# A change to a kernel

A Trainium2 kernel in raw Bass. Each change is traced through the code before it is run; then its result is given, and at the end why.

## The inputs

From the reference program:

~~~python
kernel_name = 'mk_adj_seq_d1_adj_128_027991'
_drawn_inputs = setup_inputs
def setup_inputs(seed: int = 0):
    np.random.seed(seed)
    _w = jnp.asarray
    def _rec_inputs():
        import jax
        import jax.numpy as jnp
        _gk = jax.random.key(seed)
        x = -0.003407 + 1.001 * jax.random.normal(jax.random.fold_in(_gk, 1), (3327, 128), jnp.float32)
        _a = jax.random.bernoulli(jax.random.fold_in(_gk, 2), 0.00120228, (3327, 3327))
        adj = _a.astype(jnp.int32)
        return x, adj
    x, adj = _rec_inputs()
    def _L0_gnn_setup():
        import jax, jax.numpy as jnp
        import numpy as np
        LAYER_IDX = 2
        T = 5
        K = 2
        EXP_DILATION = False
        QUANTILES = (0.25, 0.5, 0.75)
        SELF_RATIO = 0.5
        USE_SELF = True
        RESIDUAL = True
        key = jax.random.key(seed)
        kx, ka, kw = jax.random.split(key, 3)
        N, D = (1024, 128)
        x = jax.random.normal(kx, (N, D), dtype=jnp.float32)
        A = (jax.random.uniform(ka, (N, N)) < 0.05).astype(jnp.int32)
        W = jax.random.normal(kw, (D, D), dtype=jnp.float32) / np.sqrt(D).astype(np.float32)
        b = jnp.zeros((D,), dtype=jnp.float32)
        return {'x': x, 'A': A, 'W': W, 'b': b}
    _L0_gnn_all = _L0_gnn_setup()
    _L0_gnn_in = {k: v for k, v in _L0_gnn_all.items() if k in ('W', 'b', )}
    del _L0_gnn_all
    return {
        "x": x,
        "adj": adj,
        "L0_gnn_W": _L0_gnn_in["W"],
        "L0_gnn_b": _L0_gnn_in["b"],
    }
def setup_inputs(seed=0):
    import zlib
    import numpy as np
    out = dict(_drawn_inputs(seed))
    spreads = {'L0_gnn_b': (0.0, 0.1)}
    factors = {}
    for name, (base, spread) in spreads.items():
        noise = np.random.default_rng([zlib.crc32(name.encode()), seed]).standard_normal(out[name].shape)
        drawn = base * np.exp(spread * noise) if base else spread * noise
        out[name] = jnp.asarray(drawn.astype(out[name].dtype))
    for name, factor in factors.items():
        out[name] = (out[name] * factor).astype(out[name].dtype)
    return out
~~~

## The kernel

This version passes the check below. Parts that the changes do not touch are left out, as marked.

~~~python
from contextlib import ExitStack
import concourse.bass as bass
import numpy as np
from concourse import mybir
F32 = mybir.dt.float32
BF16 = mybir.dt.bfloat16
I32 = mybir.dt.int32
U32 = mybir.dt.uint32
ALU = mybir.AluOpType
ACT = mybir.ActivationFunctionType
AX = mybir.AxisListType
P = 128
D = 128
NT = 26
NP = NT * P
BLOCKS = ((0, 3), (3, 6), (6, 9), (9, 12), (12, 15), (15, 18), (18, 22), (22, 26))
COUNT_FIRST = (7, 12, 14, 18, 19)
NB = len(BLOCKS)
PAIRS = 3
ALONE = 2 * PAIRS
LAST = NB - 1
HALF = 64
OUT_OF_CLASS = 512
SPACE = 32
RING = 6
IN_FLIGHT = 3
STRIPS = 4
SW = NP // STRIPS
HW = SW // 2
QW = SW // 4
QSTEP = 256
ID_BITS = 10
KEYS = 8
MID = 16
LASTCODE = (1 << (ID_BITS + STRIPS - 1)) + (1 << ID_BITS) - 1
TABLE = LASTCODE + 1 - (1 << ID_BITS)
DUMMY = NP
NDUMMY = NB * P + MID
ROWS = DUMMY + NDUMMY
BIG = float(np.finfo(np.float32).max)
THIRD_HALF = float(np.float32(0.5) * np.float32(1.0 / 3.0))
UNIT = float(1 << ID_BITS)
WARM = 12
WARM_LATE = 3
WIDE = 4
EARLY = BLOCKS[3][1]
def block_of(t):
    return next(b for b, (first, end) in enumerate(BLOCKS) if first <= t < end)
def last_tile(b):
    return BLOCKS[b][1] - 1
def rows_of(b):
    return (BLOCKS[b][1] - BLOCKS[b][0]) * P
def build(nc, N, x_table, xT_in, adj, wT_in, b, flag_rows, out):
    with ExitStack() as ctx:
        def sb(name, shape, dt):
            return ctx.enter_context(nc.sbuf_tensor(name, shape, dt))
        def psum(name, shape, dt=F32):
            return ctx.enter_context(nc.psum_tensor(name, shape, dt))
        def sem(name):
            return ctx.enter_context(nc.semaphore(name))
        adj_ring = [sb(f"adj{i}", [P, NP], I32) for i in range(RING)]
        sq_ring = [sb(f"sq{i}", [P, NP], BF16) for i in range(RING)]
        xT = sb("xT", [P, NP], F32)
        wT = sb("wT", [P, D], F32)
# ... lines 65 to 71 left out
        ones_bf = sb("ones_bf", [P, P], BF16)
        ones_f = sb("ones_f", [P, P], F32)
        before, whole = [sb("before", [P, P], BF16)[:]], [sb("whole", [P, P], BF16)[:]]
# ... lines 75 to 97 left out
        rec = sb("rec", [P, NB, 35], F32)
# ... lines 99 to 116 left out
        valid = sb("valid", [P, NB], F32)
# ... lines 118 to 152 left out
        mbad = sb("mbad", [MID, 1], F32)
# ... lines 154 to 166 left out
        bad = sb("bad", [P, NB + 2 * NT], F32)
        bad_t = sb("bad_t", [P, 2, NB], F32)
        places = sb("places", [P, NT, 2], F32)
        negative = sb("negative", [P, 2 * NT], F32)
        slow_sum = sb("slow_sum", [P, 1], F32)
        slow_n = sb("slow_n", [P, 1], I32)
        over_i = sb("over_i", [P, NT], I32)
# ... lines 174 to 191 left out
        def place_of(t):
            return ps_class[t % 2][:, t // 2, :]
        a_row = adj_ring[0]
        nbr = adj_ring[1][:].bitcast(F32)
# ... lines 196 to 199 left out
        def late_at(b):
            return late_pairs[:, b - 2, :] if b < 4 else late_spots[:, b - 4, 0:rows_of(b)]
        ps_w = [[psum(f"ps_w{i}{h}", [P, 512]) for h in range(2)] for i in range(2)]
        ps_place = psum("ps_place", [P, 512])
        ps_out = [psum(f"ps_out{i}", [P, 512]) for i in range(2)]
        ps_comb = psum("ps_comb", [P, 512])
        ps_class = [bank[:, 0:NT].rearrange("p (t c) -> p t c", c=2) for bank in (ps_place, ps_out[1])]
        ps_mid = ps_w[0][0][:, 0:NB]
        ps_mT = ps_w[0][0][:, 256:512]
        ps_mrec = ps_w[0][1][0:MID, 0:35]
        ps_my = ps_w[0][1][0:MID, 128:128 + D]
        ps_slow = ps_place[:, 96:97]
        ps_mkeys = ps_place[:, 64:64 + MID]
        ps_mn = ps_w[0][1][:, 256:256 + 5 * MID].rearrange("p (q m) -> p q m", m=MID)
        s_const = sem("pool_constants_ready")
        s_vconst = sem("vector_constants_ready")
        s_pool_step = sem("pool_step")
        s_step = sem("vector_step")
        s_bzero = sem("bias_rows_cleared")
        s_w_in = sem("weights_loaded")
        s_b_in = sem("bias_column_loaded")
        s_xT = sem("xT_loaded")
        s_xT_late = sem("xT_end_loaded")
        s_adj = [sem(f"adj_loaded{i}") for i in range(RING)]
        s_sq = sem("adj_squared")
        s_kept = sem("places_kept")
        s_class = sem("rows_classed")
        s_place = sem("places_counted")
        s_hot = sem("hot_ready")
        s_w = sem("words_filled")
        s_wread = sem("words_read")
# ... lines 231 to 254 left out
        s_comb = sem("comb_ready")
# ... lines 256 to 268 left out
        s_slps = sem("slow_count_in_psum")
# ... lines 270 to 277 left out
        s_slsum = sem("slow_summed")
        s_sln = sem("slow_count_ready")
# ... lines 280 to 290 left out
        def _(sp):
            def load(t):
                if t >= RING:
                    sp.wait_ge(s_sq, t - RING + 1)
                if t >= IN_FLIGHT:
                    u = t - IN_FLIGHT
                    sp.wait_ge(s_adj[u % RING], 16 * (u // RING + 1))
                sp.dma_start(adj_ring[t % RING][:], adj[t * P:(t + 1) * P, :]).then_inc(s_adj[t % RING], 16)
            def write_out(u):
                first, end = BLOCKS[u]
                sp.wait_ge(s_res, u + 1)
                sp.dma_start(out[first * P:end * P, :].rearrange("(t p) d -> p t d", p=P),
                             res[u % 2][:, 0:end - first, :]).then_inc(s_out[u], 16)
            for t in range(NT):
                load(t)
            sp.dma_start(xT[:, 0:EARLY * P], xT_in[:, 0:EARLY * P]).then_inc(s_xT, 16)
            sp.dma_start(xT[:, EARLY * P:NP], xT_in[:, EARLY * P:NP]).then_inc(s_xT_late, 16)
            sp.dma_start(b_col[:], b.rearrange("(d a) -> d a", a=1)).then_inc(s_b_in, 16)
            for u in range(LAST):
                write_out(u)
            for h in range(2):
                at = (BLOCKS[LAST][0] + 2 * h) * P
                if h == 0:
                    sp.wait_ge(s_res, LAST + 1)
                else:
                    sp.wait_ge(s_res_late, 1)
                sp.dma_start(out[at:at + 2 * P, :].rearrange("(t p) d -> p t d", p=P),
                             res[LAST % 2][:, 2 * h:2 * h + 2, :]).then_inc(s_out[LAST], 16)
            sp.wait_ge(s_sln, 1)
            n_slow = sp.value_load(slow_n[0:1, 0:1], min_val=0, max_val=N)
            with sp.If(n_slow > 0):
                for u in range(LAST):
                    sp.wait_ge(s_out[u], 16)
                sp.wait_ge(s_out[LAST], 32)
                sp.wait_ge(s_scat, 16)
                sp.dma_start(flag_rows[0:NP].rearrange("(t p) -> p t", p=P), over_i[:],
                             allow_slow_non_contiguous=True).then_inc(s_slsc, 16)
                sp.wait_ge(s_slbad, 16 * (NB + 1))
                sp.dma_start(slow_row, flag_rows[0:N].rearrange("(a n) -> a n", a=1)).then_inc(s_slin, 16)
                sp.wait_ge(s_slin, 16)
                with sp.Fori(0, N) as r:
                    is_slow = sp.value_load(slow_row[0:1, bass.ds(r, 1)], min_val=0, max_val=1)
                    with sp.If(is_slow > 0):
                        sp.dma_start(a_row[:, 0:N], adj[bass.ds(r, 1), 0:N].broadcast_to([P, N])).then_inc(s_ra, 16)
# ... lines 335 to 345 left out
        def _(pool):
            steps = [0]
            def step(ins):
                steps[0] += 1
                ins.then_inc(s_pool_step, 1)
                pool.wait_ge(s_pool_step, steps[0])
            def numbers(ap, pattern, base, by_partition):
                return nc.gpsimd.iota(ap, pattern, base=base, channel_multiplier=by_partition,
                                      allow_small_or_imprecise_dtypes=True)
# ... lines 355 to 409 left out
            def gather(slots, indices, k, landed):
                nc.gpsimd.indirect_dma_start(
                    slots[:, k, :], None, x_table, bass.IndirectOffsetOnAxis(ap=indices[:, k:k + 1], axis=0),
                    bounds_check=TABLE - 1, oob_is_err=False).then_inc(landed, 16)
            def gather_pair(j):
                pool.wait_ge(s_idx_a, j + 1)
                for k in range(4):
                    gather(gath_a, idx_a, k, s_gath_a)
                pool.wait_ge(s_idx_b, j + 1)
                if j >= 2:
                    pool.wait_ge(s_pads, j - 1)
                for k in range(KEYS):
                    gather(gath_b[j % 2], idx_b[j % 2], k, s_gath_b[j % 2])
            def gather_alone(i):
                pool.wait_ge(s_idx_s, i + 1)
                for k in range(KEYS):
                    gather(gath_s[i], idx_s[i], k, s_gath_s[i])
            for j in range(PAIRS):
                gather_pair(j)
            gather_alone(0)
            gather_alone(1)
            pool.wait_ge(s_midx, 1)
            pool.wait_ge(s_mpads, 1)
            for u in range(2):
                gather(mgath, midx, u, s_mgath)
            for b in range(LAST):
                pool.wait_ge(s_out[b], 16)
            pool.wait_ge(s_mrow, 1)
            pool.wait_ge(s_my, 1)
            nc.gpsimd.indirect_dma_start(
                out, bass.IndirectOffsetOnAxis(ap=mrow[:], axis=0), my[:], None,
                bounds_check=ROWS - 1, oob_is_err=True, compute_op=ALU.add).then_inc(s_scat, 16)
            pool.wait_ge(s_sln, 1)
            n_slow = pool.value_load(slow_n[0:1, 0:1], min_val=0, max_val=N)
            with pool.If(n_slow > 0):
                pool.wait_ge(s_slsc, 16)
                pool.wait_ge(s_slidx, 1)
                flags = flag_rows.rearrange("(r a) -> r a", a=1)
                for c in range(NB + 1):
                    n = P if c < NB else MID
                    nc.gpsimd.indirect_dma_start(
                        flags, bass.IndirectOffsetOnAxis(ap=flag_idx[0:n, c:c + 1], axis=0), ones_i[0:n, :], None,
                        bounds_check=ROWS - 1, oob_is_err=True).then_inc(s_slbad, 16)
                pool.wait_ge(s_slbad, 16 * (NB + 1))
        @block.scalar
        def _(act):
            def square(t):
                act.wait_ge(s_adj[t % RING], 16 * (t // RING + 1))
                if t >= RING:
                    act.wait_ge(s_w, t - RING + 1)
                with nc.allow_low_precision(reason="sums up to 256 are whole in bf16, larger ones stay large"):
                    nc.scalar.activation(sq_ring[t % RING][:], adj_ring[t % RING][:], ACT.Square,
                                         accum_out=meta[:, t, 0:1]).then_inc(s_sq, 1)
            def class_rows(t):
                act.wait_ge(s_sq, t + 1)
                b = block_of(t)
                n = meta[:, t, 0:1]
                six = b % 2 if b < ALONE else 0
                if b < ALONE:
                    nc.scalar.activation(classes[:, t, 1 - six:2 - six], n, ACT.Sign, bias=edges[:, 1:2])
                nc.scalar.activation(classes[:, t, six:six + 1], n, ACT.Sign, bias=edges[:, 0:1]).then_inc(s_class, 1)
            def write_pads(j):
                act.wait_ge(s_first, j - 1)
                nc.scalar.activation(gath_b[j % 2][:, KEYS - 2:KEYS, :], pads[:], ACT.Copy).then_inc(s_pads, 1)
            def comb_copy(b):
                n = rows_of(b)
                act.wait_ge(s_combps, b + 1)
                if b >= 2:
                    act.wait_ge(s_outps, b - 1)
                nc.scalar.activation(comb[b % 2][:, 0:n], ps_comb[:, 0:n], ACT.Copy).then_inc(s_comb, 1)
            def out_copy(b):
                n = rows_of(b) // P
                act.wait_ge(s_outps, b + 1)
                if b >= 2:
                    act.wait_ge(s_out[b - 2], 16)
                nc.scalar.activation(res[b % 2][:, 0:n, :], ps_out[b % 2][:, 0:n * D].rearrange("p (t d) -> p t d", d=D),
                                     ACT.Copy).then_inc(s_res, 1)
            def find_spots(b):
                at = late_at(b)
                act.wait_ge(s_rows, b // 2 + 1 if b < ALONE else b - PAIRS + 1)
                nc.scalar.activation(at, row_nos[:, 0:rows_of(b)], ACT.Square, bias=row_use[:, b:b + 1],
                                     scale=-1.0).then_inc(s_near, 1)
                act.wait_ge(s_near, b - 1)
                nc.scalar.activation(at, at, ACT.Relu, bias=ones_f[:, 0:1], scale=-1.0).then_inc(s_spots_late, 1)
            nc.scalar.dma_start(wT[:], wT_in).then_inc(s_w_in, 16)
            act.wait_ge(s_bzero, 1)
            for k in range(3):
                nc.scalar.dma_start(b_rows[k * SPACE:k * SPACE + 1, :], b.rearrange("(a d) -> a d", a=1)
                                    ).then_inc(s_w_in, 16)
            for t in range(NT):
                square(t)
                if t == 0:
                    act.wait_ge(s_const, 1)
                class_rows(t)
                if t == 8:
                    act.wait_ge(s_vconst, 1)
                    for u in range(2):
                        last = nc.scalar.activation(mgath[:, u, :], mid_pads[:], ACT.Copy)
                    last.then_inc(s_mpads, 1)
                if t == 16:
                    write_pads(2)
                if t == 19:
                    comb_copy(0)
            act.wait_ge(s_sq, 22)
            find_spots(2)
            find_spots(3)
            find_spots(4)
            find_spots(5)
            find_spots(6)
            act.wait_ge(s_hot, NT)
            for k in range(2):
                last = nc.scalar.activation(places[:, k:NT:2, :], ps_class[k], ACT.Copy)
            last.then_inc(s_kept, 1)
            comb_copy(1)
            out_copy(0)
            out_copy(1)
            act.wait_ge(s_mrec, 1)
            nc.scalar.activation(mrec[:], ps_mrec, ACT.Copy)
            nc.scalar.activation(mwords[:], ps_mrec[:, 3:35], ACT.Copy, scale=UNIT).then_inc(s_mcopy, 1)
            comb_copy(2)
            out_copy(2)
            comb_copy(3)
            find_spots(7)
            out_copy(3)
            comb_copy(4)
            out_copy(4)
            comb_copy(5)
            out_copy(5)
            act.wait_ge(s_mlast, 1)
            nc.scalar.activation(mspots[:], row_nos[0:MID, :], ACT.Square, bias=mlast[:, 2:3],
                                 scale=-1.0).then_inc(s_mnear, 1)
            act.wait_ge(s_mnear, 1)
            nc.scalar.activation(mspots[:], mspots[:], ACT.Relu, bias=ones_f[0:MID, 0:1],
                                 scale=-1.0).then_inc(s_mspots, 1)
            comb_copy(6)
            out_copy(6)
            act.wait_ge(s_mT, 1)
            for sign in range(2):
                for u in range(2):
                    last = nc.scalar.activation(
                        mval[:, sign, :, u * 8:u * 8 + 8],
                        ps_mT[:, u * P:(u + 1) * P].rearrange("p (m s) -> p m s", s=8), ACT.Copy,
                        scale=-1.0 if sign else 1.0)
            last.then_inc(s_mval, 1)
            act.wait_ge(s_myps, 1)
            nc.scalar.activation(my[:], ps_my, ACT.Copy).then_inc(s_my, 1)
            act.wait_ge(s_combps, NB)
            nc.scalar.activation(comb[LAST % 2][:, 0:2 * P], ps_comb[:, 0:2 * P], ACT.Copy).then_inc(s_comb, 1)
            act.wait_ge(s_outps, LAST + 1)
            act.wait_ge(s_out[LAST - 2], 16)
            nc.scalar.activation(res[LAST % 2][:, 0:2, :], ps_out[1][:, 0:2 * D].rearrange("p (t d) -> p t d", d=D),
                                 ACT.Copy).then_inc(s_res, 1)
        @block.tensor
        def _(pe):
            def count_places(t):
                pe.wait_ge(s_class, t + 1)
                b = block_of(t)
                first = BLOCKS[b][0]
                at = place_of(t)
                nc.tensor.matmul(at, level_row, level[:, t, :], start=True, stop=False, skip_group_check=True)
                for u in range(first, t + 1):
                    up = before if u == t else whole
                    if b < ALONE:
                        six = b % 2
                        nc.tensor.matmul(at, up[0], classes[:, u, :], start=False, stop=False, skip_group_check=True)
                        last = nc.tensor.matmul(at[:, six:six + 1], up[1], classes[:, u, 1 - six:2 - six],
                                                start=False, stop=(u == t), skip_group_check=True)
                    else:
                        last = nc.tensor.matmul(at[:, 0:1], up[0], classes[:, u, 0:1], start=False, stop=(u == t),
                                                skip_group_check=True)
                last.then_inc(s_place, 1)
            def number_words(b):
                if b >= 2:
                    pe.wait_ge(s_wread, b - 1)
                for h in range(2):
                    part = slice(h * HW, (h + 1) * HW)
                    nc.tensor.matmul(ps_w[b % 2][h][:, 0:HW], unit_rows[:], word_no[:, part],
                                     start=True, stop=False, skip_group_check=True)
            def fill_words(t):
                b = block_of(t)
                end = t == last_tile(b)
                pe.wait_ge(s_hot, t + 1)
                for s in range(STRIPS):
                    for h in range(2):
                        first = s * SW + h * HW
                        last = nc.tensor.matmul(ps_w[b % 2][h][:, 0:HW], hot[t % 3][:, s, :],
                                                sq_ring[t % RING][:, first:first + HW], start=False,
                                                stop=end and s == STRIPS - 1, skip_group_check=True)
                    if s == 0:
                        nc.tensor.matmul(ps_w[b % 2][0][:, HW:HW + 3], hot[t % 3][:, 0, :], meta[:, t, :],
                                         start=False, stop=end, skip_group_check=True)
                last.then_inc(s_w, 1)
            def count_mid():
                pe.wait_ge(s_midsum, 1)
                nc.tensor.matmul(ps_mid, before[0], is_mid[:], start=True, stop=False, skip_group_check=True)
                nc.tensor.matmul(ps_mid[:, 1:NB], whole[0], mid_sum[:, 0:NB - 1], start=False, stop=True,
                                 skip_group_check=True).then_inc(s_mplace, 1)
            def collect_mid():
                pe.wait_ge(s_mhot, 1)
                for b in range(NB):
                    last = nc.tensor.matmul(ps_mrec, hot_mid[:, b, :], rec[:, b, :], start=(b == 0), stop=(b == NB - 1))
                last.then_inc(s_mrec, 1)
            def turn(b):
                pe.wait_ge(s_agg_a, b // 2 + 1)
                pe.wait_ge(s_agg_b, b // 2 + 1)
                if b < 2:
                    pe.wait_ge(s_spots, b + 1)
                    at = spots[b][:]
                else:
                    pe.wait_ge(s_spots_late, b - 1)
                    at = late_at(b)
                if b >= 1:
                    pe.wait_ge(s_comb, b)
                nc.tensor.matmul(ps_comb[:, 0:rows_of(b)], agg[:, b, :], at, start=True, stop=True).then_inc(s_combps, 1)
            def own_part(b):
                first, end = BLOCKS[b]
# ... lines 626 to 632 left out
                if b == 1:
                    pe.wait_ge(s_kept, 1)
                if b >= 2:
                    pe.wait_ge(s_res, b - 1)
# ... lines 637 to 640 left out
                for t in range(first, end):
                    nc.tensor.matmul(bank[:, (t - first) * D:(t - first + 1) * D], xT[:, t * P:(t + 1) * P], w_dense[:],
                                     start=False, stop=False, skip_group_check=True)
            def listed_part(b):
                first, end = BLOCKS[b]
                pe.wait_ge(s_comb, b + 1)
                for t in range(end - first):
                    last = nc.tensor.matmul(ps_out[b % 2][:, t * D:(t + 1) * D], comb[b % 2][:, t * P:(t + 1) * P],
                                            w_pool[:], start=False, stop=True, skip_group_check=True)
                last.then_inc(s_outps, 1)
            last_first, last_end = BLOCKS[LAST]
            def last_bank(t):
                return ps_out[1 - t // 2][:, t % 2 * D:t % 2 * D + D]
            def own_part_last():
                pe.wait_ge(s_res, LAST)
                for h in range(2):
                    nc.tensor.matmul(ps_out[1 - h][:, 0:2 * D], ones_bf[0:3 * SPACE, :],
                                     b_parts[:, 0:2, :].rearrange("p t d -> p (t d)"), start=True, stop=False,
                                     skip_group_check=True)
                for t in range(WIDE):
                    nc.tensor.matmul(last_bank(t), xT[:, (last_first + t) * P:(last_first + t + 1) * P], w_dense[:],
                                     start=False, stop=False, skip_group_check=True)
            def keep_busy(n):
                for _ in range(n):
                    nc.tensor.matmul(ps_w[1][1][:, 0:HW], ones_bf[:], sq_ring[0][:, 0:HW], start=True, stop=True)
            def turn_alone():
                pe.wait_ge(s_spots_late, ALONE - 1)
                pe.wait_ge(s_comb, ALONE)
                for k, part in enumerate((order[:, 1, :], pick[:, 0, :], pick[:, 1, :])):
                    pe.wait_ge(s_picks, k + 1)
                    last = nc.tensor.matmul(ps_comb[:], part, late_at(ALONE), start=(k == 0), stop=(k == 2))
                last.then_inc(s_combps, 1)
            def turn_last():
                pe.wait_ge(s_spots_late, LAST - 1)
                pe.wait_ge(s_comb, LAST)
                pe.wait_ge(s_agg_s, 1)
                for h, bank in enumerate((ps_comb, ps_w[1][0])):
                    nc.tensor.matmul(bank[:, 0:2 * P], agg[:, LAST, :], late_spots[:, 3, 2 * h * P:(2 * h + 2) * P],
                                     start=True, stop=True).then_inc(s_combps, 1)
            def long_part(h):
                if h == 0:
                    pe.wait_ge(s_mspots, 1)
                    pe.wait_ge(s_my, 1)
                for t in range(2 * h, 2 * h + 2):
                    nc.tensor.matmul(last_bank(t), mspots[:, t * P:(t + 1) * P], my[:], start=False, stop=False,
                                     skip_group_check=True)
            def listed_part_last():
                for t in range(WIDE):
                    if t == 0:
                        pe.wait_ge(s_comb, NB)
                    if t == 2:
                        pe.wait_ge(s_comb_late, 1)
                    last = nc.tensor.matmul(last_bank(t), comb[LAST % 2][:, t * P:(t + 1) * P], w_pool[:], start=False,
                                            stop=True, skip_group_check=True)
                    if t % 2:
                        last.then_inc(s_outps, 1)
            pe.wait_ge(s_const, 1)
            count_places(0)
            for t in range(NT):
                if t + 1 < NT and t in COUNT_FIRST:
                    count_places(t + 1)
                if t == BLOCKS[block_of(t)][0]:
                    number_words(block_of(t))
                fill_words(t)
                if t + 1 < NT and t not in COUNT_FIRST:
                    count_places(t + 1)
                if t == 17:
                    turn(0)
            turn(1)
            own_part(0)
            listed_part(0)
            count_mid()
            own_part(1)
            listed_part(1)
            collect_mid()
            turn(2)
# ... lines 717 to 725 left out
            turn(5)
            pe.wait_ge(s_mkeys, 1)
            nc.tensor.matmul(ps_mkeys, spread[:], mkeys[:], start=True, stop=True).then_inc(s_mspread, 1)
            listed_part(5)
            own_part(6)
            turn_alone()
            pe.wait_ge(s_mdiag, 1)
            nc.tensor.matmul(ps_w[0][1][:, 256:256 + 5 * MID], ones_f[0:MID, :],
                             mdiag[:].rearrange("p q m -> p (q m)"), start=True, stop=True).then_inc(s_mwide, 1)
            listed_part(6)
            pe.wait_ge(s_mgath, 32)
            for u in range(2):
                last = nc.tensor.transpose(ps_mT[:, u * P:(u + 1) * P], mgath[:, u, :], ident[:])
            last.then_inc(s_mT, 1)
            own_part_last()
            keep_busy(WARM)
            pe.wait_ge(s_magg, 1)
            nc.tensor.matmul(ps_my, maggT[:], wT[:], start=True, stop=True).then_inc(s_myps, 1)
            keep_busy(WARM_LATE)
            for h in range(2):
                long_part(h)
            turn_last()
            listed_part_last()
            pe.wait_ge(s_slsum, 1)
            nc.tensor.matmul(ps_slow, ones_f[:], slow_sum[:], start=True, stop=False)
            nc.tensor.matmul(ps_slow, ones_f[0:MID, :], mbad[:], start=False, stop=True).then_inc(s_slps, 1)
            pe.wait_ge(s_sln, 1)
            n_slow = pe.value_load(slow_n[0:1, 0:1], min_val=0, max_val=N)
            with pe.If(n_slow > 0):
                pe.wait_ge(s_slin, 16)
                with pe.Fori(0, N) as r:
                    is_slow = pe.value_load(slow_row[0:1, bass.ds(r, 1)], min_val=0, max_val=1)
                    with pe.If(is_slow > 0):
                        pe.wait_ge(s_rc, 1)
                        pe.sem_clear(s_rc)
                        nc.tensor.matmul(ps_comb[:, 0:1], wT[:], comb_col[:], start=True, stop=True).then_inc(s_rp, 1)
        @block.vector
        def _(dve):
            v = nc.vector
            steps = [0]
            def did(ins):
                steps[0] += 1
                ins.then_inc(s_step, 1)
                return steps[0]
            def need(n):
                dve.wait_ge(s_step, n)
            def step(ins):
                need(did(ins))
            def restart():
                dve.sem_clear(s_step)
                steps[0] = 0
# ... lines 777 to 804 left out
            def place_rows(t):
# ... lines 806 to 811 left out
                for c in range(classed):
                    part = slice(c * n, (c + 1) * n)
                    last = v.scalar_tensor_tensor(
                        out=at[:, :, part], in0=slot_code[:, 0:n].unsqueeze(1).broadcast_to([P, STRIPS, n]),
                        scalar=place_of(t)[:, c:c + 1], in1=strip_unit[:].unsqueeze(2).broadcast_to([P, STRIPS, n]),
                        op0=ALU.is_equal, op1=ALU.mult)
                last.then_inc(s_hot, 1)
            def list_words(b):
                dve.wait_ge(s_w, last_tile(b) + 1)
                bank = ps_w[b % 2]
                did(v.tensor_copy(rec[:, b, 0:3], bank[0][:, HW:HW + 3]))
                for q in range(4):
                    last = v.max(rec[:, b, 3 + 8 * q:11 + 8 * q], bank[q // 2][:, q % 2 * QW:q % 2 * QW + QW])
                step(last)
                dve.sem_inc(s_wread, 1)
            def find_keys(blocks):
# ... lines 828 to 831 left out
                g1 = did(v.tensor_scalar(gone[:, 0, 0:k], n, 8.0, 3.0, ALU.is_ge, ALU.add))
                v.tensor_scalar(is_mid[:, first:end], n, 11.0, 2.0, ALU.is_ge, ALU.mult).then_inc(s_ismid, 1)
                did(v.tensor_scalar(halves[:, 0:k], n, 8.5, -0.5, ALU.is_ge, ALU.add))
                need(whole)
# ... lines 836 to 871 left out
            def turned(out_, keys_):
                return v.tensor_scalar(out_, keys_, -1.0, float(LASTCODE), ALU.mult, ALU.add)
# ... lines 874 to 894 left out
            def list_alone(i):
                b = ALONE + i
                find_keys((b,))
                turned(idx_s[i][:], keys[:, 0, :]).then_inc(s_idx_s, 1)
                seen = did(v.tensor_scalar(found[:, 0, :], keys[:, 0, :], UNIT, None, ALU.is_ge))
                h2 = did(v.tensor_scalar(halves[:, 1:2], rec[:, b, 0:1], 6.5, -0.5, ALU.is_le, ALU.add))
                need(seen)
                counted = did(v.tensor_reduce(n_found[:, 0:1], found[:, 0, :], AX.X, ALU.add))
                need(h2)
                did(v.tensor_scalar(bound_s[i][:], halves[:], -BIG, 2.0, ALU.mult, ALU.mult))
                need(counted)
                step(v.tensor_tensor(valid[:, b:b + 1], n_found[:, 0:1], target[:, 0:1], ALU.is_equal))
                step(v.tensor_tensor(row_use[:, b:b + 1], row_off[:, b:b + 1], valid[:, b:b + 1], ALU.mult))
                dve.sem_inc(s_rows, 1)
            def find_spots(b):
                v.tensor_scalar(spots[b][:], row_nos[:, 0:rows_of(b)], row_use[:, b:b + 1], None,
                                ALU.is_equal).then_inc(s_spots, 1)
            def place_mid():
                dve.wait_ge(s_mplace, 1)
                v.tensor_tensor(hot_mid[:], slot_code[:, 0:MID].unsqueeze(1).broadcast_to([P, NB, MID]),
                                ps_mid.unsqueeze(2).broadcast_to([P, NB, MID]), ALU.is_equal).then_inc(s_mhot, 1)
                did(v.tensor_scalar(bad_t[:, 1, :], ps_mid, float(MID - OUT_OF_CLASS), None, ALU.is_lt))
            def low_high(dst_lo, dst_hi, a, c):
                if dst_lo is not None:
                    last = v.tensor_tensor(dst_lo, a, c, ALU.min)
                if dst_hi is not None:
                    last = v.tensor_tensor(dst_hi, a, c, ALU.max)
                did(last)
            def layer_done():
                need(steps[0])
            def pool_a(j):
# ... lines 926 to 934 left out
            def sort_pairs(slots):
                pg = slots[:].rearrange("p (a c) d -> p a c d", c=2)
                pb = quads_b[:].rearrange("p q (h c) d -> p (q h) c d", c=2)
                low_high(pb[:, :, 0, :], pb[:, :, 1, :], pg[:, :, 0, :], pg[:, :, 1, :])
                layer_done()
            def sort_quads():
                qa = quads_a[:].rearrange("p q (h c) d -> p q h (c d)", h=2)
                qb = quads_b[:].rearrange("p q (h c) d -> p q h (c d)", h=2)
                low_high(qa[:, :, 0, :], qa[:, :, 1, :], qb[:, :, 0, :], qb[:, :, 1, :])
            def merge_quads():
                A, B, S = quads_a, quads_b, merged
                layer_done()
                low_high(B[:, :, 1, :], B[:, :, 2, :], A[:, :, 1, :], A[:, :, 2, :])
                layer_done()
                low_high(S[:, 3:11:7, :], S[:, 1:9:7, :], B[:, 0, 1:3, :], B[:, 1, 1:3, :])
                low_high(S[:, 11, :], None, A[:, 0, 3, :], A[:, 1, 3, :])
                low_high(None, S[:, 0, :], A[:, 0, 0, :], A[:, 1, 0, :])
                layer_done()
            def merge_middle():
                S = merged
                low_high(S[:, 4:6, :], S[:, 6:8, :], S[:, 10:12, :], S[:, 0:2, :])
                layer_done()
            def pool_b_ends():
                S, T = merged, order
                v.tensor_tensor(T[:, 3, :], S[:, 3, :], S[:, 4, :], ALU.max)
                step(v.tensor_tensor(T[:, 0:3, :], S[:, 3:8:2, :], S[:, 4:9:2, :], ALU.min))
            def pool_b_picks(j):
                T = order
                v.scalar_tensor_tensor(out=pick[:, 0, :], in0=T[:, 0, :], scalar=bound_b[j % 2][:, 0:1],
                                       in1=T[:, 3, :], op0=ALU.max, op1=ALU.min)
                step(v.tensor_tensor(pick[:, 1, :], T[:, 1, :], T[:, 2, :], ALU.add))
                v.tensor_tensor(agg[hi, 2 * j, :], pick[hi, 0, :], pick[hi, 1, :], ALU.add)
                step(v.tensor_tensor(agg[lo, 2 * j + 1, :], pick[lo, 0, :], pick[lo, 1, :], ALU.add))
                dve.sem_inc(s_agg_b, 1)
            def gathered_b(j):
                dve.wait_ge(s_gath_b[j % 2], KEYS * 16 * (j // 2 + 1))
            def pick_last():
                S, T = merged, order
                dve.wait_ge(s_combps, ALONE + 1)
                v.tensor_tensor(T[:, 3:5, :], S[:, 3:6:2, :], S[:, 4:7:2, :], ALU.max)
                step(v.tensor_tensor(T[:, 0:3, :], S[:, 3:8:2, :], S[:, 4:9:2, :], ALU.min))
                first = did(v.scalar_tensor_tensor(out=pick[:, 0, :], in0=T[:, 0, :], scalar=bound_s[1][:, 0:1],
                                                   in1=T[:, 3, :], op0=ALU.max, op1=ALU.min))
                v.scalar_tensor_tensor(out=pick[:, 1, :], in0=T[:, 4, :], scalar=bound_s[1][:, 1:2],
                                       in1=T[:, 2, :], op0=ALU.max, op1=ALU.min)
                need(first)
                step(v.tensor_tensor(pick[:, 2, :], pick[:, 0, :], T[:, 1, :], ALU.add))
                v.tensor_tensor(agg[:, LAST, :], pick[:, 2, :], pick[:, 1, :], ALU.add).then_inc(s_agg_s, 1)
            def copy_comb_half():
                dve.wait_ge(s_combps, NB + 1)
                v.tensor_copy(comb[LAST % 2][:, 2 * P:4 * P], ps_w[1][0][:, 0:2 * P]).then_inc(s_comb_late, 1)
            def copy_last_half():
                dve.wait_ge(s_outps, LAST + 2)
                dve.wait_ge(s_out[LAST - 2], 16)
                v.tensor_copy(res[LAST % 2][:, 2:4, :],
                              ps_out[0][:, 0:2 * D].rearrange("p (t d) -> p t d", d=D)).then_inc(s_res_late, 1)
            for t in range(NT):
# ... lines 992 to 1034 left out
                if t == 21:
                    pool_b_ends()
                    pool_b_picks(1)
                    list_words(6)
                if t == 22:
                    list_alone(0)
                if t == 23:
                    pool_a(2)
                    gathered_b(2)
                    sort_pairs(gath_b[0])
                    dve.sem_inc(s_first, 1)
                if t == 24:
                    sort_quads()
                    merge_quads()
            merge_middle()
            pool_b_ends()
            list_words(7)
            list_alone(1)
            place_mid()
            pool_b_picks(2)
            S, T = merged, order
            gath = gath_s[0]
            pg = gath[:].rearrange("p (a c) d -> p a c d", c=2)
            pb = quads_b[:].rearrange("p q (h c) d -> p (q h) c d", c=2)
            qa = quads_a[:].rearrange("p q (h c) d -> p q h (c d)", h=2)
            qb = quads_b[:].rearrange("p q (h c) d -> p q h (c d)", h=2)
            n = mrec[:, 0:1]
            flat = mcodes[:].rearrange("p w s -> p (w s)")
            dve.wait_ge(s_gath_s[0], KEYS * 16)
            did(v.tensor_tensor(pb[:, :, 0, :], pg[:, :, 0, :], pg[:, :, 1, :], ALU.min))
            dve.wait_ge(s_mcopy, 1)
            g1 = did(v.tensor_scalar(mgone[:, 0:1], n, 12.0, 5.0, ALU.is_ge, ALU.add))
            v.tensor_scalar(mless2[:], n, -2.0, None, ALU.add)
            pairs = did(v.tensor_tensor(pb[:, :, 1, :], pg[:, :, 0, :], pg[:, :, 1, :], ALU.max))
# ... lines 1069 to 1071 left out
            need(g1)
            g2 = did(v.scalar_tensor_tensor(out=mgone[:, 1:2], in0=n, scalar=14.0, in1=mgone[:, 0:1], op0=ALU.is_ge,
                                            op1=ALU.add))
            need(pairs)
# ... lines 1076 to 1085 left out
            A, B = quads_a, quads_b
# ... lines 1087 to 1155 left out
            need(chosen)
            chosen = did(v.tensor_reduce(midx_f[:], msel[:], AX.X, ALU.add))
            need(chosen)
            v.tensor_copy(midx[:], midx_f[:]).then_inc(s_midx, 1)
            dve.wait_ge(s_gath_s[1], KEYS * 16)
            pg = gath_s[1][:].rearrange("p (a c) d -> p a c d", c=2)
            low_high(pb[:, :, 0, :], pb[:, :, 1, :], pg[:, :, 0, :], pg[:, :, 1, :])
            layer_done()
            low_high(qa[:, :, 0, :], qa[:, :, 1, :], qb[:, :, 0, :], qb[:, :, 1, :])
            layer_done()
            low_high(B[:, :, 1, :], B[:, :, 2, :], A[:, :, 1, :], A[:, :, 2, :])
            layer_done()
            low_high(S[:, 3:11:7, :], S[:, 1:9:7, :], B[:, 0, 1:3, :], B[:, 1, 1:3, :])
            low_high(S[:, 11, :], None, A[:, 0, 3, :], A[:, 1, 3, :])
            low_high(None, S[:, 0, :], A[:, 0, 0, :], A[:, 1, 0, :])
            layer_done()
            low_high(S[:, 4:6, :], S[:, 6:8, :], S[:, 10:12, :], S[:, 0:2, :])
            layer_done()
            dve.wait_ge(s_mval, 1)
            for m in range(MID):
                for sign in range(2):
                    last = v.max(msort[:, sign, m, :], mval[:, sign, m, :])
            did(last)
            layer_done()
            dve.wait_ge(s_mwide, 1)
            v.tensor_tensor(mpart[:, :, 0:4].rearrange("p m (s c) -> p s m c", c=2), msort[:, :, :, 4:6],
                            ps_mn[:, 0:4, :].rearrange("p (s c) m -> p s m c", c=2), ALU.mult)
            did(v.tensor_tensor(mpart[:, :, 4], msort[:, 1, :, 7], ps_mn[:, 4, :], ALU.mult))
            layer_done()
            v.tensor_reduce(maggT[:], mpart[:], AX.X, ALU.add).then_inc(s_magg, 1)
            pick_last()
            dve.wait_ge(s_kept, 1)
            counts = rec[:, :, 0]
            first_alone = BLOCKS[ALONE][0]
            pair_rows, alone_rows = places[:, 0:first_alone, :], places[:, first_alone:NT, :]
            bad_rows = bad[:, NB:].rearrange("p (t c) -> p t c", c=2)
            signs = negative[:].rearrange("p (t c) -> p t c", c=2)
            did(v.tensor_scalar(negative[:], places[:].rearrange("p t c -> p (t c)"), 0.0, None, ALU.is_lt))
            did(v.scalar_tensor_tensor(out=bad_t[:, 0, :], in0=counts, scalar=6.0, in1=valid[:], op0=ALU.is_ge,
                                       op1=ALU.subtract))
            layer_done()
            v.scalar_tensor_tensor(out=bad_rows[:, 0:first_alone, :], in0=pair_rows,
                                   scalar=float(HALF - OUT_OF_CLASS), in1=signs[:, 0:first_alone, :],
                                   op0=ALU.is_ge, op1=ALU.mult)
            v.scalar_tensor_tensor(out=bad_rows[:, first_alone:NT, :], in0=alone_rows,
                                   scalar=float(P - OUT_OF_CLASS), in1=signs[:, first_alone:NT, :],
                                   op0=ALU.is_ge, op1=ALU.mult)
            did(v.tensor_tensor(bad[:, 0:NB], bad_t[:, 0, :], bad_t[:, 1, :], ALU.subtract))
            layer_done()
            did(v.tensor_tensor(over_i[:], bad_rows[:, :, 0], bad_rows[:, :, 1], ALU.add))
            v.tensor_reduce(slow_sum[:], bad[:], AX.X, ALU.add).then_inc(s_slsum, 1)
            copy_comb_half()
            copy_last_half()
            dve.wait_ge(s_slps, 1)
            v.tensor_copy(slow_n[:], ps_slow).then_inc(s_sln, 1)
            dve.wait_ge(s_sln, 1)
            n_slow = dve.value_load(slow_n[0:1, 0:1], min_val=0, max_val=N)
            with dve.If(n_slow > 0):
                restart()
                step(v.tensor_copy(flag_t[:], dummy_row[:]))
                step(v.tensor_tensor(flag_t[:, 0:NB], rec[:, :, 1], rec[:, :, 2], ALU.add))
                step(v.tensor_tensor(flag_t[:, 0:NB], flag_t[:, 0:NB], dummy_row[:, 0:NB], ALU.subtract))
                step(v.tensor_tensor(flag_t[:, 0:NB], flag_t[:, 0:NB], bad[:, 0:NB], ALU.mult))
                step(v.tensor_tensor(flag_t[:, 0:NB], flag_t[:, 0:NB], dummy_row[:, 0:NB], ALU.add))
                step(v.scalar_tensor_tensor(out=flag_t[0:MID, NB:NB + 1], in0=moff[:], scalar=mbad[:, 0:1],
                                            in1=dummy_row[0:MID, NB:NB + 1], op0=ALU.mult, op1=ALU.add))
                v.tensor_copy(flag_idx[:], flag_t[:]).then_inc(s_slidx, 1)
                step(v.memset(ranked, 0.0))
                dve.wait_ge(s_slin, 16)
                with dve.Fori(0, N) as r:
                    is_slow = dve.value_load(slow_row[0:1, bass.ds(r, 1)], min_val=0, max_val=1)
                    with dve.If(is_slow > 0):
                        restart()
# ... lines 1229 to 1283 left out
def lay_out(x, adj, W):
    N = x.shape[0]
# ... lines 1286 to 1298 left out
def kernel(**inputs):
# ... lines 1300 to 1303 left out
    N = x.shape[0]
# ... lines 1305 to 1307 left out
    args = [nc.dram_tensor(name, a.shape, mybir.dt.from_np(a.dtype), kind="ExternalInput").ap()
            for name, a in arrays.items()]
    args.append(nc.dram_tensor("flag_rows", (ROWS,), I32, kind="Internal").ap())
    args.append(nc.dram_tensor("out_0", (ROWS, D), F32, kind="ExternalOutput").ap())
# ... lines 1312 to 1315 left out
~~~

## The check

Each version is built for the chip and then run in the instruction-level simulator with its race detector on. The run must end, and the outputs must be finite and agree with the reference within bounds. A version can fail by a data race, a semaphore race, a deadlock, NaN or inf, wrong values, a read of memory that it has not written, or a refusal by the build. The simulator fills memory that was never written with NaN and refuses most reads of bytes that still belong to an earlier tile.

## Change 1, to the kernel above

~~~diff
--- before.py
+++ after.py
@@ -42,6 +42,7 @@
 UNIT = float(1 << ID_BITS)
 WARM = 12
 WARM_LATE = 3
+WARM_TILE = 3
 WIDE = 4
 EARLY = BLOCKS[3][1]
 def block_of(t):
@@ -208,7 +209,7 @@
         ps_mT = ps_w[0][0][:, 256:512]
         ps_mrec = ps_w[0][1][0:MID, 0:35]
         ps_my = ps_w[0][1][0:MID, 128:128 + D]
-        ps_slow = ps_place[:, 96:97]
+        ps_slow = ps_w[0][1][:, 384:385]
         ps_mkeys = ps_place[:, 64:64 + MID]
         ps_mn = ps_w[0][1][:, 256:256 + 5 * MID].rearrange("p (q m) -> p q m", m=MID)
         s_const = sem("pool_constants_ready")
@@ -308,6 +309,8 @@
             sp.dma_start(b_col[:], b.rearrange("(d a) -> d a", a=1)).then_inc(s_b_in, 16)
             for u in range(LAST):
                 write_out(u)
+            sp.wait_ge(s_sln, 1)
+            n_slow = sp.value_load(slow_n[0:1, 0:1], min_val=0, max_val=N)
             for h in range(2):
                 at = (BLOCKS[LAST][0] + 2 * h) * P
                 if h == 0:
@@ -316,8 +319,6 @@
                     sp.wait_ge(s_res_late, 1)
                 sp.dma_start(out[at:at + 2 * P, :].rearrange("(t p) d -> p t d", p=P),
                              res[LAST % 2][:, 2 * h:2 * h + 2, :]).then_inc(s_out[LAST], 16)
-            sp.wait_ge(s_sln, 1)
-            n_slow = sp.value_load(slow_n[0:1, 0:1], min_val=0, max_val=N)
             with sp.If(n_slow > 0):
                 for u in range(LAST):
                     sp.wait_ge(s_out[u], 16)
@@ -432,6 +433,8 @@
             pool.wait_ge(s_mpads, 1)
             for u in range(2):
                 gather(mgath, midx, u, s_mgath)
+            pool.wait_ge(s_sln, 1)
+            n_slow = pool.value_load(slow_n[0:1, 0:1], min_val=0, max_val=N)
             for b in range(LAST):
                 pool.wait_ge(s_out[b], 16)
             pool.wait_ge(s_mrow, 1)
@@ -439,8 +442,6 @@
             nc.gpsimd.indirect_dma_start(
                 out, bass.IndirectOffsetOnAxis(ap=mrow[:], axis=0), my[:], None,
                 bounds_check=ROWS - 1, oob_is_err=True, compute_op=ALU.add).then_inc(s_scat, 16)
-            pool.wait_ge(s_sln, 1)
-            n_slow = pool.value_load(slow_n[0:1, 0:1], min_val=0, max_val=N)
             with pool.If(n_slow > 0):
                 pool.wait_ge(s_slsc, 16)
                 pool.wait_ge(s_slidx, 1)
@@ -516,10 +517,6 @@
             find_spots(4)
             find_spots(5)
             find_spots(6)
-            act.wait_ge(s_hot, NT)
-            for k in range(2):
-                last = nc.scalar.activation(places[:, k:NT:2, :], ps_class[k], ACT.Copy)
-            last.then_inc(s_kept, 1)
             comb_copy(1)
             out_copy(0)
             out_copy(1)
@@ -542,7 +539,6 @@
             nc.scalar.activation(mspots[:], mspots[:], ACT.Relu, bias=ones_f[0:MID, 0:1],
                                  scale=-1.0).then_inc(s_mspots, 1)
             comb_copy(6)
-            out_copy(6)
             act.wait_ge(s_mT, 1)
             for sign in range(2):
                 for u in range(2):
@@ -551,6 +547,7 @@
                         ps_mT[:, u * P:(u + 1) * P].rearrange("p (m s) -> p m s", s=8), ACT.Copy,
                         scale=-1.0 if sign else 1.0)
             last.then_inc(s_mval, 1)
+            out_copy(6)
             act.wait_ge(s_myps, 1)
             nc.scalar.activation(my[:], ps_my, ACT.Copy).then_inc(s_my, 1)
             act.wait_ge(s_combps, NB)
@@ -660,9 +657,9 @@
                 for t in range(WIDE):
                     nc.tensor.matmul(last_bank(t), xT[:, (last_first + t) * P:(last_first + t + 1) * P], w_dense[:],
                                      start=False, stop=False, skip_group_check=True)
-            def keep_busy(n):
+            def keep_busy(n, bank):
                 for _ in range(n):
-                    nc.tensor.matmul(ps_w[1][1][:, 0:HW], ones_bf[:], sq_ring[0][:, 0:HW], start=True, stop=True)
+                    nc.tensor.matmul(bank[:, 0:HW], ones_bf[:], sq_ring[0][:, 0:HW], start=True, stop=True)
             def turn_alone():
                 pe.wait_ge(s_spots_late, ALONE - 1)
                 pe.wait_ge(s_comb, ALONE)
@@ -702,8 +699,14 @@
                 if t == BLOCKS[block_of(t)][0]:
                     number_words(block_of(t))
                 fill_words(t)
+                if t == 22:
+                    pe.wait_ge(s_comb, 1)
+                if 22 <= t < NT - 1:
+                    keep_busy(WARM_TILE, ps_comb)
                 if t + 1 < NT and t not in COUNT_FIRST:
                     count_places(t + 1)
+                if 22 <= t < NT - 1:
+                    keep_busy(WARM_TILE, ps_comb)
                 if t == 17:
                     turn(0)
             turn(1)
@@ -732,23 +735,23 @@
             pe.wait_ge(s_mdiag, 1)
             nc.tensor.matmul(ps_w[0][1][:, 256:256 + 5 * MID], ones_f[0:MID, :],
                              mdiag[:].rearrange("p q m -> p (q m)"), start=True, stop=True).then_inc(s_mwide, 1)
+            pe.wait_ge(s_slsum, 1)
+            nc.tensor.matmul(ps_slow, ones_f[:], slow_sum[:], start=True, stop=False)
+            nc.tensor.matmul(ps_slow, ones_f[0:MID, :], mbad[:], start=False, stop=True).then_inc(s_slps, 1)
             listed_part(6)
             pe.wait_ge(s_mgath, 32)
             for u in range(2):
                 last = nc.tensor.transpose(ps_mT[:, u * P:(u + 1) * P], mgath[:, u, :], ident[:])
             last.then_inc(s_mT, 1)
             own_part_last()
-            keep_busy(WARM)
+            keep_busy(WARM, ps_w[1][1])
             pe.wait_ge(s_magg, 1)
             nc.tensor.matmul(ps_my, maggT[:], wT[:], start=True, stop=True).then_inc(s_myps, 1)
-            keep_busy(WARM_LATE)
+            keep_busy(WARM_LATE, ps_w[1][1])
             for h in range(2):
                 long_part(h)
             turn_last()
             listed_part_last()
-            pe.wait_ge(s_slsum, 1)
-            nc.tensor.matmul(ps_slow, ones_f[:], slow_sum[:], start=True, stop=False)
-            nc.tensor.matmul(ps_slow, ones_f[0:MID, :], mbad[:], start=False, stop=True).then_inc(s_slps, 1)
             pe.wait_ge(s_sln, 1)
             n_slow = pe.value_load(slow_n[0:1, 0:1], min_val=0, max_val=N)
             with pe.If(n_slow > 0):
@@ -1046,12 +1049,32 @@
                 if t == 24:
                     sort_quads()
                     merge_quads()
+            for k in range(2):
+                last = v.tensor_copy(places[:, k:NT:2, :], ps_class[k])
+            last.then_inc(s_kept, 1)
+            dve.wait_ge(s_kept, 1)
+            first_alone = BLOCKS[ALONE][0]
+            pair_rows, alone_rows = places[:, 0:first_alone, :], places[:, first_alone:NT, :]
+            bad_rows = bad[:, NB:].rearrange("p (t c) -> p t c", c=2)
+            signs = negative[:].rearrange("p (t c) -> p t c", c=2)
+            step(v.tensor_scalar(negative[:], places[:].rearrange("p t c -> p (t c)"), 0.0, None, ALU.is_lt))
+            v.scalar_tensor_tensor(out=bad_rows[:, 0:first_alone, :], in0=pair_rows,
+                                   scalar=float(HALF - OUT_OF_CLASS), in1=signs[:, 0:first_alone, :],
+                                   op0=ALU.is_ge, op1=ALU.mult)
+            step(v.scalar_tensor_tensor(out=bad_rows[:, first_alone:NT, :], in0=alone_rows,
+                                        scalar=float(P - OUT_OF_CLASS), in1=signs[:, first_alone:NT, :],
+                                        op0=ALU.is_ge, op1=ALU.mult))
+            did(v.tensor_tensor(over_i[:], bad_rows[:, :, 0], bad_rows[:, :, 1], ALU.add))
             merge_middle()
-            pool_b_ends()
             list_words(7)
             list_alone(1)
             place_mid()
+            did(v.scalar_tensor_tensor(out=bad_t[:, 0, :], in0=rec[:, :, 0], scalar=6.0, in1=valid[:], op0=ALU.is_ge,
+                                       op1=ALU.subtract))
+            pool_b_ends()
+            did(v.tensor_tensor(bad[:, 0:NB], bad_t[:, 0, :], bad_t[:, 1, :], ALU.subtract))
             pool_b_picks(2)
+            v.tensor_reduce(slow_sum[:], bad[:], AX.X, ALU.add).then_inc(s_slsum, 1)
             S, T = merged, order
             gath = gath_s[0]
             pg = gath[:].rearrange("p (a c) d -> p a c d", c=2)
@@ -1171,6 +1194,8 @@
             layer_done()
             low_high(S[:, 4:6, :], S[:, 6:8, :], S[:, 10:12, :], S[:, 0:2, :])
             layer_done()
+            dve.wait_ge(s_slps, 1)
+            v.tensor_copy(slow_n[:], ps_slow).then_inc(s_sln, 1)
             dve.wait_ge(s_mval, 1)
             for m in range(MID):
                 for sign in range(2):
@@ -1184,30 +1209,8 @@
             layer_done()
             v.tensor_reduce(maggT[:], mpart[:], AX.X, ALU.add).then_inc(s_magg, 1)
             pick_last()
-            dve.wait_ge(s_kept, 1)
-            counts = rec[:, :, 0]
-            first_alone = BLOCKS[ALONE][0]
-            pair_rows, alone_rows = places[:, 0:first_alone, :], places[:, first_alone:NT, :]
-            bad_rows = bad[:, NB:].rearrange("p (t c) -> p t c", c=2)
-            signs = negative[:].rearrange("p (t c) -> p t c", c=2)
-            did(v.tensor_scalar(negative[:], places[:].rearrange("p t c -> p (t c)"), 0.0, None, ALU.is_lt))
-            did(v.scalar_tensor_tensor(out=bad_t[:, 0, :], in0=counts, scalar=6.0, in1=valid[:], op0=ALU.is_ge,
-                                       op1=ALU.subtract))
-            layer_done()
-            v.scalar_tensor_tensor(out=bad_rows[:, 0:first_alone, :], in0=pair_rows,
-                                   scalar=float(HALF - OUT_OF_CLASS), in1=signs[:, 0:first_alone, :],
-                                   op0=ALU.is_ge, op1=ALU.mult)
-            v.scalar_tensor_tensor(out=bad_rows[:, first_alone:NT, :], in0=alone_rows,
-                                   scalar=float(P - OUT_OF_CLASS), in1=signs[:, first_alone:NT, :],
-                                   op0=ALU.is_ge, op1=ALU.mult)
-            did(v.tensor_tensor(bad[:, 0:NB], bad_t[:, 0, :], bad_t[:, 1, :], ALU.subtract))
-            layer_done()
-            did(v.tensor_tensor(over_i[:], bad_rows[:, :, 0], bad_rows[:, :, 1], ALU.add))
-            v.tensor_reduce(slow_sum[:], bad[:], AX.X, ALU.add).then_inc(s_slsum, 1)
             copy_comb_half()
             copy_last_half()
-            dve.wait_ge(s_slps, 1)
-            v.tensor_copy(slow_n[:], ps_slow).then_inc(s_sln, 1)
             dve.wait_ge(s_sln, 1)
             n_slow = dve.value_load(slow_n[0:1, 0:1], min_val=0, max_val=N)
             with dve.If(n_slow > 0):
~~~

### Trace

1. Hunks in order.
 - Constant `WARM_TILE = 3`.
 - `ps_slow` moves from `ps_place[:, 96:97]` to `ps_w[0][1][:, 384:385]`.
 - SP: `s_sln` wait and `value_load` move before the last two output DMAs.
 - Pool: the same pair moves before the waits for the scatter.
 - ACT: the copies into `places` and the `s_hot` wait are removed; `out_copy(6)` moves behind the `mval` copies.
 - PE: `keep_busy(n, bank)`; for t = 22, 23, 24 two batches of three matmuls into `ps_comb`, reading `sq_ring[0]`; the slow-count matmuls move before `listed_part(6)`.
 - DVE: `places`, `negative`, `bad_rows`, `over_i`, `bad_t`, `slow_sum` are computed early; `slow_n` is copied before `s_mval`; the old block goes.

2. Columns of `ps_w[0][1]`: `ps_mrec` 0:35, `ps_my` 128:256, `ps_mn` 256:336, `ps_slow` 384. No overlap among these four, and 385 is below 512. The `start=True` of the slow matmul clears written-bits over the bank, not data, as the Trainium skill states for PSUM. `ps_mn` is a finished one-matmul group by then, and `ps_my` begins its own group later with `start=True`. The two slow matmuls are adjacent on PE, so the second finds the bits it needs.

3. Does PE write that bank while another engine reads it? DVE reads `ps_mn` only after `dve.wait_ge(s_slps, 1)`, which now stands before `s_mval`. DVE's read of `ps_slow` precedes the `s_magg` increment through the `layer_done()` waits, and PE writes `ps_my` only after `pe.wait_ge(s_magg, 1)`. DVE's reads of `ps_mn` and `ps_slow` are ordered by those two waits.

4. Deadlock around `s_slps`? PE needs `s_slsum`, incremented after `pool_b_picks(2)` on DVE, and `s_mdiag`, whose producer is in left-out lines. DVE needs `s_slps` before `s_mval`; PE gives it before `listed_part(6)` and before `s_mT`. ACT gives `s_comb` 7 before waiting for `s_mT`, so `listed_part(6)` runs. PE issues the transposes before `own_part_last`, which waits `s_res` 7; ACT gives that after `s_mval`. No cycle appears. SP and Pool wait `s_sln` with nothing upstream depending on the DMAs they hold back: `s_out[LAST - 2]` is block 5, written before SP's new wait.

5. `mbad`: PE reads it after `s_slsum`, which formerly followed everything in DVE's middle section. Now `s_slsum` fires before that section. Whether the write of `mbad` precedes the `s_mdiag` increment is in the left-out lines, so the point stays open and carries no weight.

6. `places` on DVE. The loop over NT ends with `place_rows(25)`, which reads `place_of(25)`; its wait is left out, but it needs the final count. The next writer of `ps_out[1]` is `own_part(1)`, behind `pe.wait_ge(s_kept, 1)`. The two copies share one increment on the later, and DVE is a strict FIFO. `ps_place` is written next for `ps_mkeys`, after `s_mkeys` from later DVE work.

7. DVE data order. `negative` is a `step`; `bad_rows` is followed by a `step`; `over_i` and `bad_t[:, 0, :]` are `did`, and the last `step` of `pool_b_ends` waits the whole count, as each `need` takes a cumulative value. `bad_t[:, 1, :]` comes from `place_mid`, also `did`, before that step. `bad[:, 0:NB]` is followed by the steps in `pool_b_picks(2)`, before `slow_sum` reads it. `rec[:, 7, 0]` and `valid` come from `list_words(7)` and `list_alone(1)`, both earlier. `merged` is not touched between `merge_middle` and `pool_b_ends` in the printed lines.

8. `ps_comb` as the warm bank. `turn(0)` after t = 17 writes it; ACT's `comb_copy(0)` follows `class_rows(19)` and gives `s_comb` 1. PE at t = 22 has `pe.wait_ge(s_comb, 1)` before the first batch. The next reader is `comb_copy(1)`, after `turn(1)` raises `s_combps` to 2, later on PE. The output side is ordered.

9. The moving operand of the warm matmuls: `sq_ring[0][:, 0:HW]`, HW = 3328/4/2 = 416. Slot 0 holds t = 0, 6, 12, 18, 24. Is it still while PE reads it at t = 22? ACT writes it in `square(24)`: `act.wait_ge(s_adj[0], 16 * 5)` and `act.wait_ge(s_w, 24 - 6 + 1)`, that is `s_w` ≥ 19. `s_w` 19 is raised by `fill_words(18)`, the last real user of slot 0's old contents. Nothing in that wait covers a PE read after `fill_words(22)`.

10. Could another wait hold `square(24)` back behind the t = 22 batches? ACT's earlier waits include: `class_rows(23)` on `s_sq` 24, `square(23)` on `s_w` 18, `write_pads(2)` on `s_first`, `comb_copy(0)` on `s_combps` 1, besides `s_adj` in each square and `s_bzero`, `s_const` and `s_vconst` before. The load of tile 24 waits `s_sq` ≥ 19 and `s_adj[3]` for tile 21. None is incremented by PE after `fill_words(22)`. So the write is not ordered after the read.

11. Could the write be ordered before the read? At the first batch of t = 22, PE has waited `s_class` 23 (for `count_places(22)`), `s_hot` 23 and `s_comb` 1. ACT's `s_class` 23 precedes `square(23)`. After `count_places(23)` PE knows `s_class` 24, still before `square(24)`. At t = 23 `fill_words(23)` waits `s_hot` 24, which DVE raises from place counts of tile 23. Only `count_places(24)`, with `s_class` 25, comes after `square(24)`, and it sits between the two batches of t = 23. DVE's left-out loop lines could hold other waits, but the printed chain gives no reason for hot 23 to depend on square 24.

12. Thus three batches, both at t = 22 and the first at t = 23, read `sq_ring[0]` with no order against ACT's write of tile 24. The later batches, at t = 23 second and t = 24, read after `square(24)`; its next writer would be tile 30, which does not exist. The old WARM batches ran after all squares, so the hazard is new. The results in `ps_comb` are discarded, so values do not suffer, but the access conflict does exist.

13. `out_copy(6)` after `mval`: `res[0]` is guarded by `s_out[4]`; `ps_out[0]` is next written after `s_res` 7. Closed.

14. Weighing: one unordered read and write of SBUF found from printed waits, on every run's dependency graph; `mbad` is open and would be the same class. No deadlock or wrong value precedes it. The forecast is a data race on `sq_ring[0]` between the PE warm matmuls at t = 22 and ACT's `square(24)`.

Verdict before the run: it fails with a data race (chance of passing: 6 in 100).

### Result

The version failed with a data race.

~~~text
RaceCondition: Single-core race (core 0)
WRITE(sq0) without proper synchronization with prior op READ(sq0) which is PE instruction #351, but this WRITE is only synchronized with PE instructions through #281.
Prior Instruction I-1182 :  PE Matmult out=[dt.float32@ps_comb_set:[[512, 128], [1, 416]]] in=[dt.bfloat16@sq0_set:[[3328, 128], [1, 416]], dt.bfloat16@ones_bf_set:[[128, 128], [1, 128]]] start_tensor_calc=True stop_tensor_calc=True tile_size=(128, 128) tile_position=(0, 0) 
Current Instruction I-683 : ACT Activation wait:S[words_filled]>=19 out=[dt.bfloat16@sq0_set:[[3328, 128], [1, 3328]], dt.bfloat16@meta_set+72:[[78, 128], [1, 1]]] in=[dt.int32@adj0_set:[[3328, 128], [1, 3328]], 0, 1, 0] func=ActivationFunctionType.Square  update:S[adj_squared]++1
~~~

## Trying a fix

Steps 9 to 12 found it: PE's READ(sq0) is `keep_busy`, the ACT WRITE waiting `words_filled` >= 19 is `square(24)`. Loop batches need a slot with no later writer: the one `fill_words(t)` just read. Step 5's `mbad` gets the printed `s_midx` order.

~~~diff
--- before.py
+++ after.py
@@ -658,7 +658,7 @@
                     nc.tensor.matmul(last_bank(t), xT[:, (last_first + t) * P:(last_first + t + 1) * P], w_dense[:],
                                      start=False, stop=False, skip_group_check=True)
-            def keep_busy(n, bank):
+            def keep_busy(n, bank, slot=0):
                 for _ in range(n):
-                    nc.tensor.matmul(bank[:, 0:HW], ones_bf[:], sq_ring[0][:, 0:HW], start=True, stop=True)
+                    nc.tensor.matmul(bank[:, 0:HW], ones_bf[:], sq_ring[slot][:, 0:HW], start=True, stop=True)
             def turn_alone():
                 pe.wait_ge(s_spots_late, ALONE - 1)
@@ -703,9 +703,9 @@
                     pe.wait_ge(s_comb, 1)
                 if 22 <= t < NT - 1:
-                    keep_busy(WARM_TILE, ps_comb)
+                    keep_busy(WARM_TILE, ps_comb, t % RING)
                 if t + 1 < NT and t not in COUNT_FIRST:
                     count_places(t + 1)
                 if 22 <= t < NT - 1:
-                    keep_busy(WARM_TILE, ps_comb)
+                    keep_busy(WARM_TILE, ps_comb, t % RING)
                 if t == 17:
                     turn(0)
@@ -737,4 +737,5 @@
                              mdiag[:].rearrange("p q m -> p (q m)"), start=True, stop=True).then_inc(s_mwide, 1)
             pe.wait_ge(s_slsum, 1)
+            pe.wait_ge(s_midx, 1)
             nc.tensor.matmul(ps_slow, ones_f[:], slow_sum[:], start=True, stop=False)
             nc.tensor.matmul(ps_slow, ones_f[0:MID, :], mbad[:], start=False, stop=True).then_inc(s_slps, 1)
~~~

Tiles 22, 23 and 24 are the last contents of slots 4, 5 and 0, and `fill_words(t)` has already read them, so no later `square` writes there. The late batches keep slot 0. The `s_midx` wait puts the slow count behind the middle section that likely writes `mbad`. A cycle would need a left-out DVE wait before `s_midx` on later PE work, which is unlikely. Left-out aliases or a race hidden so far remain the risk. Chance of passing: 82 in 100.

The patched version passed the check.

The run confirms that the patched version has no reported race; it was not run on a chip. Reading `sq_ring[t % RING]` cures the fault and keeps every batch. A slot with no later writer is not the only one that would serve: a slot whose next write is ordered after the batch would do as well. The added `pe.wait_ge(s_midx, 1)` rests on a guess at left-out lines about `mbad`, and no run tested it alone. It makes the slow-count matmuls, and `listed_part(6)` behind them on PE, wait for the `midx` copy.

## Why change 1 failed

The deciding rule comes from the code and the message: where one engine's compute instructions write a ring slot and another engine's read it, the slot's next write must be ordered, by some chain of waits, after every read of the contents it replaces, and a read of the new contents after that write. `s_w` counts only fills, so a filler matmul that PE issues after the fill that `square` waits for is not covered by that wait. Before the change the slot-0 reads stood after the tile loop, where `count_places(25)` had already waited for `s_class` 26, beyond every square.

On a chip, likely no output changes in the failing version (not run): the read does not alter `sq_ring[0]`, and `turn(1)` restarts `ps_comb` with `start=True` before `comb_copy(1)` reads its first 384 columns. The Trainium skill calls unsynchronized access a real hazard in general, but the code discards what these reads produce.

The trace in hindsight. Steps 9 to 12 decided it, and their wait and unordered read hold. Step 11 allowed for unseen DVE waits; the message confirms that none ordered the pair. Step 5 left `mbad` open, resting on left-out lines, and the runs do not settle it: the first stopped at the `sq0` race, and the patched version adds the `s_midx` wait before the matmul that reads `mbad`. The moves of steps 4 and 6 stay in the patched version, and the check found no deadlock or race in them.

To carry over. When filler matmuls are moved into a loop that still recycles a ring, check whether some chain of waits orders the slot's next write after the filler, or the filler after that write. For the writer's own wait, count whether the value it waits for is raised after the filler or already by an earlier consumer.
